# A change to a kernel

A Trainium2 kernel in Tile for eight cores. Each change is traced through the code before it is run; then its result is given, and at the end why.

## The inputs

From the reference program:

~~~python
kernel_name = 'mk_conv_attn_hybrid_d2_conv_nchw512_r2_37b21f'
~~~

The reference program's inputs, by name, type and shape, before any split over the cores:

~~~text
x: bfloat16 [16, 256, 32, 32]
L0_conv_Wq: bfloat16 [32, 256]
L0_conv_bq: bfloat16 [32]
L0_conv_Wk: bfloat16 [32, 256]
L0_conv_bk: bfloat16 [32]
L0_conv_Wv: bfloat16 [32, 256]
L0_conv_bv: bfloat16 [32]
L0_conv_Wo: bfloat16 [256, 32]
L0_conv_bo: bfloat16 [256]
L0_conv_gamma: bfloat16 [1]
L1_attn_K1_w: bfloat16 [256, 256]
L1_attn_K1_b: bfloat16 [256]
L1_attn_Q1_w: bfloat16 [256, 256]
L1_attn_K2_w: bfloat16 [256, 256]
L1_attn_K2_b: bfloat16 [256]
L1_attn_Q2_w: bfloat16 [256, 256]
L1_attn_V_w: bfloat16 [256, 256]
L1_attn_lambda_q1: bfloat16 [8, 1]
L1_attn_lambda_k1: bfloat16 [8, 1]
L1_attn_lambda_q2: bfloat16 [8, 1]
L1_attn_lambda_k2: bfloat16 [8, 1]
L1_attn_gn_w: bfloat16 [256]
L1_attn_gn_b: bfloat16 [256]
L1_attn_out_w: bfloat16 [256, 256]
L1_attn_out_b: bfloat16 [256]
L1_ffn_router: bfloat16 [256, 8]
L1_ffn_shared_gate: bfloat16 [256, 128]
L1_ffn_shared_up: bfloat16 [256, 128]
L1_ffn_shared_down: bfloat16 [128, 256]
L1_ffn_W_gate: bfloat16 [8, 256, 128]
L1_ffn_W_up: bfloat16 [8, 256, 128]
L1_ffn_W_down: bfloat16 [8, 128, 256]
~~~

## The kernel

This version passes the check below. Parts that the changes do not touch are left out, as marked.

~~~python
import concourse.bass as bass
from concourse import mybir
from concourse.kernels.custom_comms.operand import get_peer_info
from concourse.libnrt import PhysicalAddress
from concourse.replica_groups import logical_to_physical_core_id
BF = mybir.dt.bfloat16
F32 = mybir.dt.float32
I32 = mybir.dt.int32
AF = mybir.ActivationFunctionType
ALU = mybir.AluOpType
AX = mybir.AxisListType
NB = 2
C = 256
N = 1024
H = 8
E = 8
SCALE = 1.0 / (32.0 ** 0.5)
SAFE_SCORE = 60.0
QUIET = 4
def input_shard_spec():
    return {"x": (("core_a", "core_b", "hbm"), None, None, None)}
def kernel(tc, ins, outs):
    nc = tc.nc
    out = outs[0]
    V, S, G, T, D = nc.vector, nc.scalar, nc.gpsimd, nc.tensor, nc.sync
    from contextlib import ExitStack
    with ExitStack() as ctx:
        ctx.enter_context(nc.allow_low_precision(reason="bf16 activations"))
        W = ctx.enter_context(tc.tile_pool(name="w", bufs=1))
        A1 = ctx.enter_context(tc.tile_pool(name="act1", bufs=1))
        A2 = ctx.enter_context(tc.tile_pool(name="act2", bufs=2))
        P = ctx.enter_context(tc.tile_pool(name="ps", bufs=1, space=bass.MemoryType.PSUM))
        ET = mybir.EngineType
        with tc.manual_schedule(engines={ET.PE, ET.Activation, ET.DVE, ET.Pool}):
            body(tc, nc, ins, out, W, A1, A2, P, V, S, G, T, D)
def body(tc, nc, ins, out, W, A1, A2, P, V, S, G, T, D):
    cnt = [0]
    def nm(s):
        cnt[0] += 1
        return f"{s}{cnt[0]}"
    def wt(shape, dt=BF, name="w"):
        n = nm(name)
        return W.tile(shape, dt, name=n, tag=n)
    def psS():
        return P.tile([128, 1024], F32, name=nm("pS"), tag="S", bufs=3)
    fl = {"i": 0, "o": None, "hold": None, "tail": None}
    def psF():
        fl["i"] = fl["i"] ^ 1 if fl["o"] is None else fl["o"] ^ 1
        return P.tile([128, 512], F32, name=nm("pF"), tag=f"F{fl['i']}", bufs=1)[:]
    def psO():
        fl["o"] = (fl["i"] if fl["hold"] is None else fl["hold"]) ^ 1
        return P.tile([128, 512], F32, name=nm("pO"), tag=f"F{fl['o']}", bufs=1)
    def psG():
        if fl["tail"] is None:
            return psF()
        fl["tail"] = fl["tail"][1], fl["tail"][0]
        return fl["tail"][0]
    def pieces(ps_fn, start=0, width=512):
        n = 512
        for c in range(0, width, n):
            yield ps_fn()[:, 0:n], slice(start + c, start + c + n)
# ... lines 62 to 72 left out
    def row_bcast(ap, n):
        return ap.rearrange("(o c) -> o c", o=1).to_broadcast([128, n])
# ... lines 75 to 87 left out
    def col2(name):
        t = wt([128, 2])
        D.dma_start(out=t[:], in_=ins[name].rearrange("(m p) -> p m", p=128))
        return t
    wn = {}
    def load_w(n):
        t = A2.tile([128, 2, 256], BF, name="wn" + n, tag="a", bufs=10)
        D.dma_start(out=t[:], in_=ins[f"L1_attn_{n}_w"].rearrange("(m p) c -> p m c", p=128))
        wn[n] = t
# ... lines 97 to 104 left out
    lam_in = wt([128, 4, 8])
    for i, n in enumerate(("q1", "k1", "q2", "k2")):
        D.dma_start(out=lam_in[:, i, :], in_=row_bcast(ins["L1_attn_lambda_" + n].rearrange("a b -> (a b)"), 8))
    xt1 = wt([128, 2, N], name="x")
# ... lines 109 to 114 left out
    wu = wt([128, 9, 2, 128], name="wu")
    wd = wt([128, 9, 256], name="wd")
    for t, nsh, nex in ((wg, "gate", "W_gate"), (wu, "up", "W_up")):
        D.dma_start(out=t[:, 0, :, :], in_=ins["L1_ffn_shared_" + nsh].rearrange("(k p) h -> p k h", p=128))
        D.dma_start(out=t[:, 1:9, :, :].rearrange("p e k h -> p (e k) h"), in_=ins["L1_ffn_" + nex].rearrange("e (k p) h -> p (e k) h", p=128))
    D.dma_start(out=wd[:, 0, :], in_=ins["L1_ffn_shared_down"][:, :])
    D.dma_start(out=wd[:, 1:9, :], in_=ins["L1_ffn_W_down"].rearrange("e h c -> h e c"))
    ident = wt([128, 128], name="ident")
    G.memset(ident[:], 0.0)
# ... lines 124 to 151 left out
    def warm(n):
        if "t" not in wtile:
            wtile["t"] = P.tile([128, 512], F32, name=nm("pW"), tag="F1", bufs=1)
        for _ in range(n):
            T.matmul(wtile["t"][:], cen[:, 0, 0:128], cen[:].rearrange("p k c -> p (k c)"), start=True, stop=True)
    warm(13)
    pt = P.tile([128, 2048], BF, name="ptw", tag="S", bufs=3)
# ... lines 159 to 175 left out
    def prep_wo():
        pt = P.tile([128, 2048], BF, name="ptwo", tag="S", bufs=3)
        for m in range(2):
            T.transpose(pt[0:32, 128 * m:128 * m + 128], wo_n[:, m, :], ident[:])
        V.tensor_copy(woT[:], pt[0:32, 0:256].rearrange("p (m c) -> p m c", m=2))
        V.tensor_copy(wv32[:], wv_ext[:])
        V.tensor_reduce(womean[:], woTf, axis=AX.X, op=ALU.add)
        V.tensor_scalar(womean[:], womean[:], 1.0 / 256, None, ALU.mult)
        V.tensor_scalar(woTc[:], woTf, womean[:, 0:1], None, ALU.subtract)
        V.scalar_tensor_tensor(woTl[:], woTf, womean[:, 0:1], woTc[:], ALU.subtract, ALU.subtract)
# ... lines 186 to 190 left out
    def prep():
        for n in ("Q1", "K1", "V", "Q2", "K2", "out"):
            pt = psF().bitcast(BF) if n == "out" else psS()[:].bitcast(BF)
            for m in range(2):
                for k in range(2):
                    T.transpose(pt[:, 256 * k + 128 * m:256 * k + 128 * m + 128], wn[n][:, m, 128 * k:128 * k + 128], ident[:])
            t = wt([128, 2, 256], name="wT" + n)
            (V.tensor_copy if n == "out" else S.copy)(t[:], pt[:, 0:512].rearrange("p (k c) -> p k c", k=2))
            wT[n] = t
            yield
    def prep_lambda():
        l2 = wt([128, 2, 8], F32)
        lv = lam_in[:].rearrange("p (a b) h -> p a b h", b=2)
        V.tensor_tensor(l2[:], lv[:, :, 0, :], lv[:, :, 1, :], ALU.mult)
        S.activation(l2[:], l2[:], AF.Exp)
        V.tensor_tensor(neglam[:], l2[:, 1, :], l2[:, 0, :], ALU.subtract)
        V.tensor_scalar(neglam[:], neglam[:], -0.2, None, ALU.add)
    def prep_out():
        wom = wt([128, 2], F32)
        V.tensor_reduce(wom[:], wT["out"][:], axis=AX.X, op=ALU.add)
        V.tensor_scalar(wom[:], wom[:], 1.0 / 256, None, ALU.mult)
        for k in range(2):
            V.tensor_scalar(outTc[:, k, :], wT["out"][:, k, :], wom[:, k:k + 1], None, ALU.subtract)
        V.tensor_copy(outb32[:], outb[:])
        V.tensor_copy(gnw32[:], gnw[:])
        V.tensor_copy(outbc[:], center_cols(outb, psF))
        yield 0.0
    def small(shape, dt=F32, name="sm", bufs=4):
        return A2.tile(shape, dt, name=nm(name), tag=name + "_" + "_".join(map(str, shape)) + str(dt), bufs=bufs)
    def center_cols(col, ps_fn):
        ps = ps_fn()
        for m in range(2):
            for k in range(2):
                T.matmul(ps[:, m:m + 1], cen[:, k, 128 * m:128 * m + 128], col[:, k:k + 1], start=(k == 0), stop=(k == 1))
        return ps[:, 0:2]
    def rsqrt(v_in, n, eps, on_pool):
        if eps:
# ... lines 228 to 246 left out
    def tmp4(name):
        return A2.tile([128, 2, N], BF, name=nm(name), tag="tmp4", bufs=4)
    def ln_apply(tcen, dst, ps_fn, out):
        fill = ps_fn is psF
        sq = None if "sq" in out else tmp4("sq")
        def square(hf, m):
            sl = slice(512 * hf, 512 * hf + 512)
            if fill:
                G.tensor_tensor(sq[:, m, sl], tcen[:, m, sl], tcen[:, m, sl], ALU.mult)
            else:
                S.activation(sq[:, m, sl], tcen[:, m, sl], AF.Square)
        def inv_std(hs):
            n = 4 * len(hs)
            ps = ps_fn()
            for j in range(n):
                for k in range(2):
                    c = 512 * hs[0] + 128 * j
                    T.matmul(ps[:, j:j + 1], sq[:, k, c:c + 128], ones_col[:], start=(j == 0 and k == 0), stop=(j == n - 1 and k == 1), skip_group_check=True)
            r = rsqrt(ps[:, 0:n], n, 1e-5, not fill)
            hi = small([128, n], BF, name="rhi")
            V.tensor_copy(hi[:], r)
# ... lines 268 to 270 left out
        def scale(hf, hi, lo, j0):
            for pb, sl in pieces(ps_fn, 512 * hf):
                n = (sl.stop - sl.start) // 128
                for j in range(n):
                    o = pb[:, 128 * j:128 * j + 128]
                    jj = sl.start // 128 - j0 + j
                    T.matmul(o, hi[:, jj:jj + 1].to_broadcast([128, 128]), ident[:], start=True, stop=False, skip_group_check=True)
                    T.matmul(o, lo[:, jj:jj + 1].to_broadcast([128, 128]), ident[:], start=False, stop=True, skip_group_check=True)
                for m in range(2):
                    V.tensor_tensor(dst[:, m, sl], tcen[:, m, sl], pb, ALU.mult)
        if fill and "sq" not in out:
            for hf in range(2):
                for m in range(2):
                    square(hf, m)
            yield 5.4
        if fill or "sq" in out:
# ... lines 287 to 291 left out
            for hf in range(2):
                scale(hf, hi, lo, 0)
                yield 0.4
        else:
            for m in range(2):
                square(0, m)
# ... lines 298 to 309 left out
    def stage_l0(b, ps_fn):
        x = x_sb[b]
        pk = ps_fn()
        for rr in range(4):
            for k in range(2):
                T.matmul(pk[:, 0:256], wkpad[:, k, rr, :], x[:, k, 256 * rr:256 * rr + 256], start=(rr == 0 and k == 0), stop=(rr == 3 and k == 1))
        kt = A2.tile([128, 8, 32], F32, name=nm("kt"), tag="kt")
        V.tensor_scalar(kt[:].rearrange("p j d -> p (j d)"), pk[:, 0:256], bk4[:, 0:1], None, ALU.add)
# ... lines 318 to 323 left out
        qt = A2.tile([128, 8, 32], F32, name=nm("qt"), tag="qt")
# ... lines 325 to 337 left out
        at = small([32, 32], F32, name="l0at")
        V.transpose(at[:], a[:])
        yield 3.5
        m1 = A2.tile([32, 257], BF, name=nm("m1"), tag="m1")
        m1l = A2.tile([32, 256], BF, name=nm("m1l"), tag="m1l")
# ... lines 343 to 350 left out
        wc = A2.tile([128, 2, 256], BF, name=nm("weffc"), tag="weffc", bufs=1)
        wcl = A2.tile([128, 2, 256], BF, name=nm("weffl"), tag="weffl", bufs=1)
        wp = A2.tile([128, 2, 256], BF, name=nm("weff"), tag="weff")
# ... lines 354 to 366 left out
        beff = A2.tile([128, 2], F32, name=nm("beff"), tag="beff")
# ... lines 368 to 374 left out
        tcn = A2.tile([128, 2, N], F32, name=nm("tcen"), tag="tcen")
        st[b].update(beff=beff, tcen=tcn)
        for hf in range(2):
            for m in range(2):
                ms = slice(128 * m, 128 * m + 128)
                for pc, sl in pieces(ps_fn, 512 * hf):
                    fl["hold"] = fl["i"]
                    for wi, w_ in enumerate((wc, wcl)):
                        for k in range(2):
                            T.matmul(pc, w_[:, k, ms], x[:, k, sl], start=(wi == 0 and k == 0), stop=(wi == 1 and k == 1))
                        if wi == 0 and ps_fn is psF:
                            yield 0.0
                    fl["hold"] = None
                    V.tensor_scalar(tcn[:, m, sl], pc, beffc[:, m:m + 1], None, ALU.add)
                    yield 0.0
        for k in range(2):
            ks = slice(128 * k, 128 * k + 128)
            pe = psF()[:, 0:256]
            T.matmul(pe, m1[:, ks], woTf, start=True, stop=False, skip_group_check=True)
            T.matmul(pe[:, ks], ident[:], ident[:], start=False, stop=True, skip_group_check=True)
            V.tensor_copy(wp[:, k, :], pe)
        st[b].update(weff=wp)
        yield 1.4
    def stage_proj(b, ps_fn):
        xn = tmp4("xn")
        qk = {}
        for n in ("Q1", "K1", "Q2", "K2"):
            qk[n] = A2.tile([128, 2, N], BF, name=nm(n), tag="p" + n)
        v = vone[b]
        st[b].update(qk=qk)
        ln = ln_apply(st[b]["tcen"], xn, ps_fn, {})
        order = [("K1", 0, 1), ("Q2", 0, 0), ("K2", 0, 0), ("V", 0), ("V", 1), ("V", 2), ("V", 3), ("K2", 0, 1),
                 ("Q1", 0, 1), ("Q2", 0, 1), ("Q1", 1, 0), ("K1", 1, 0), ("K1", 1, 1), ("Q2", 1, 0), ("K2", 1, 0), ("K2", 1, 1), ("Q1", 1, 1), ("Q2", 1, 1)]
        first = [("Q1", 0, 0), ("K1", 0, 0)]
        if ps_fn is psF:
            yield from ln
            order = first + order
        else:
            next(ln)
            yield
            next(ln)
            for item in first:
                one(b, item, xn, ps_fn)
            yield
            yield from ln
        for item in order:
            one(b, item, xn, psF)
            yield 0.0
    def one(b, item, xn, ps_fn):
        qk, v = st[b]["qk"], vone[b]
        n = item[0]
        if n == "V":
            for jj in range(2):
# ... lines 428 to 431 left out
                V.tensor_copy(v[:, j, :, 0:32], pp.rearrange("p (h d) -> p h d", h=H))
        else:
            _, m, hf = item
            t = qk[n]
            for pp, sl in pieces(ps_fn, 512 * hf):
                for k in range(2):
                    T.matmul(pp, wT[n][:, k, 128 * m:128 * m + 128], xn[:, k, sl], start=(k == 0), stop=(k == 1))
                if ps_fn is not psF:
                    if n[0] == "K":
                        S.activation(t[:, m, sl], pp, AF.Identity, bias=kb32[n][:, m:m + 1])
                    else:
                        S.copy(t[:, m, sl], pp)
                elif n[0] == "K":
                    V.tensor_scalar(t[:, m, sl], pp, kb[n][:, m:m + 1], None, ALU.add)
                else:
                    V.tensor_copy(t[:, m, sl], pp)
        ready.add((b,) + item)
# ... lines 449 to 455 left out
    def stage_bound():
        cols = wt([128, 8], F32, name="bndc")
        for i in range(4):
            n, m = str(i // 2 + 1), i % 2
            ms = slice(128 * m, 128 * m + 128)
            pg = psF()
            for z, w_ in enumerate((wT["Q" + n], wT["K" + n])):
                for k in range(2):
                    T.matmul(pg[:, 128 * z:128 * z + 128], w_[:, k, ms], w_[:, k, ms], start=(k == 0), stop=(k == 1))
            gq = A2.tile([128, 128], F32, name=nm("gq"), tag="gq", bufs=1)
            gk = A2.tile([128, 128], F32, name=nm("gk"), tag="gk", bufs=1)
# ... lines 467 to 486 left out
        yield 3.0
        one = wt([128, 1], F32, name="bndu")
        V.memset(one[:], 1.0)
        pc = psF()
        T.matmul(pc[0:1, 0:1], ok[:], one[:], start=True, stop=True)
        V.tensor_copy(safe[:], pc[0:1, 0:1])
        yield 0.5
    def attn_by_max(b):
        qk, v = st[b]["qk"], vone[b]
        o = A2.tile([128, 8, C], BF, name=nm("o"), tag="o")
        st[b]["o"] = o
        for h in range(H):
            hg, rows = h // 4, slice(32 * (h % 4), 32 * (h % 4) + 32)
            for qt in range(8):
                outs_ = []
                for n in ("1", "2"):
                    ps = psS()
                    for z in range(2):
                        T.matmul(ps[:, 512 * z:512 * z + 512], qk["Q" + n][rows, hg, 128 * qt:128 * qt + 128], qk["K" + n][rows, hg, 512 * z:512 * z + 512], start=True, stop=True)
                    m = small([128, 1], name="smax")
                    V.tensor_reduce(m[:], ps[:], axis=AX.X, op=ALU.max, negate=True)
                    V.tensor_scalar(m[:], m[:], SCALE, None, ALU.mult)
                    a = A2.tile([128, 1024], BF, name=nm("a"), tag="a", bufs=10)
                    S.activation(a[:], ps[:], AF.Exp, scale=SCALE, bias=m[:, 0:1])
                    pt = psF().bitcast(BF)
                    for kt in range(8):
                        T.transpose(pt[:, 128 * kt:128 * kt + 128], a[:, 128 * kt:128 * kt + 128], ident[:])
                    at = A2.tile([128, 1024], BF, name=nm("a"), tag="a", bufs=10)
# ... lines 515 to 523 left out
                    V.tensor_scalar(t[:], po[:, 0:32], r[:, 0:1], None, ALU.mult)
                    outs_.append(t)
                V.tensor_tensor(o[:, qt, 32 * h:32 * h + 32], outs_[0][:], outs_[1][:], ALU.add)
        for hg in range(2):
            for qc in range(4):
                landed[b, hg, qc] = 0.0
    def attn(b):
        qk, v = st[b]["qk"], vone[b]
        o = A2.tile([128, 8, C], BF, name=nm("o"), tag="o")
        st[b]["o"] = o
        units = [(hg, qc, s, kp) for hg in range(2) for qc in range(4) for s in range(2) for kp in range(4)]
        live = {}
        def scores(u):
# ... lines 537 to 539 left out
            yield (b, "K" + n, hg, kp // 2)
            qq, kk = (qk["Q1"], qk["K1"]) if s == 0 else (qk["Q2"], qk["K2"])
            ps = [psS(), psS()]
            for k2 in range(2):
                kt = 2 * kp + k2
                for h in range(4):
                    T.matmul(ps[h // 2][:].rearrange("p (h k q) -> p h k q", h=2, k=2)[:, h % 2, k2, :],
                             kk[32 * h:32 * h + 32, hg, 128 * kt:128 * kt + 128],
                             qq[32 * h:32 * h + 32, hg, 256 * qc:256 * qc + 256], start=True, stop=True)
            aa = []
            for hp in range(2):
                a = A2.tile([128, 2, 2, 256], BF, name=nm("a"), tag="a", bufs=10)
                S.activation(a[:].rearrange("p h k q -> p (h k q)"), ps[hp][:], AF.Exp, scale=SCALE)
                aa.append(a)
            live[u] = aa
        def av(u):
# ... lines 556 to 562 left out
            for h in range(4):
                for k2 in range(2):
                    for qt in range(2):
                        first = kp == 0 and h == 0 and k2 == 0 and qt == 0
                        last = kp == 3 and h == 3 and k2 == 1 and qt == 1
                        T.matmul(pov[:, qt, h, :], aa[h // 2][:, h % 2, k2, 128 * qt:128 * qt + 128], v[:, 2 * kp + k2, 4 * hg + h, :],
                                 start=first, stop=last, skip_group_check=True)
            if kp < 3:
                return
            r = small([128, 2, 4], name="den")
            V.reciprocal(r[:], pov[:, :, :, 32])
            if s == 0:
                live["o1"] = A2.tile([128, 2, 4, 32], F32, name=nm("o1"), tag="o1", bufs=2)
                V.tensor_tensor(live["o1"][:], pov[:, :, :, 0:32], r[:].rearrange("p a (h o) -> p a h o", o=1).to_broadcast([128, 2, 4, 32]), ALU.mult)
            else:
                V.tensor_tensor(r[:], r[:], neglam[:, 4 * hg:4 * hg + 4].rearrange("p (o h) -> p o h", o=1).to_broadcast([128, 2, 4]), ALU.mult)
                o2 = A2.tile([128, 2, 4, 32], F32, name=nm("o2"), tag="o2", bufs=2)
                V.tensor_tensor(o2[:], pov[:, :, :, 0:32], r[:].rearrange("p a (h o) -> p a h o", o=1).to_broadcast([128, 2, 4, 32]), ALU.mult)
                (V if (b, hg, qc) == (1, 1, 3) else G).tensor_tensor(o[:, 2 * qc:2 * qc + 2, 128 * hg:128 * hg + 128],
                                live["o1"][:].rearrange("p a h d -> p a (h d)"), o2[:].rearrange("p a h d -> p a (h d)"), ALU.add)
                landed[b, hg, qc] = clock[0] + 2.8
            fl["o"], fl["i"] = None, fl["o"]
        yield from scores(0)
        n = len(units)
        for u in range(n):
            if u + 1 < n:
                yield from scores(u + 1)
            if u % 4 == 3:
                todo = [u - 3, u - 2]
            elif u % 4 == 0 and u:
                todo = [u - 2, u - 1]
            else:
                todo = []
            yield not todo
# ... lines 597 to 601 left out
    def stage_gn(b, k, ps_fn):
        o = st[b]["o"]
        if k == 0:
            st[b].update(oT=A2.tile([128, 2, N], BF, name=nm("oT"), tag="oT"), wA=A2.tile([128, 2, 256], BF, name=nm("wA"), tag="wA"),
                         wAc=A2.tile([128, 2, 256], BF, name=nm("wAc"), tag="wAc"), bc=A2.tile([128, 2], BF, name=nm("bc"), tag="bc"))
        oT, wA, wAc, bc = (st[b][n] for n in ("oT", "wA", "wAc", "bc"))
        stt = small([128, 4, 6], name="bst")
        for qc in range(4):
# ... lines 610 to 612 left out
            for j in range(2):
                T.transpose(ptv[:, 128 * j:128 * j + 128], o[:, 2 * qc + j, 128 * k:128 * k + 128], ident[:])
            if fl["tail"] is None:
                V.tensor_copy(oT[:, k, 256 * qc:256 * qc + 256], ptv[:, 0:256])
                V.bn_stats(stt[:, qc, :], oT[:, k, 256 * qc:256 * qc + 256])
            else:
                V.bn_stats(stt[:, qc, :], ptv[:, 0:256])
                S.copy(oT[:, k, 256 * qc:256 * qc + 256], ptv[:, 0:256])
# ... lines 621 to 631 left out
        V.scalar_tensor_tensor(var[:], ge[:, 0:1], ge[:, 2:3], ge[:, 1:2], ALU.mult, ALU.add)
        tail = fl["tail"] is not None
        rs = rsqrt(var[:], 1, 0, tail)
        yield 2.4
# ... lines 636 to 641 left out
    def stage_post(b, ps_fn):
# ... lines 643 to 647 left out
        biasc = A2.tile([128, 2], F32, name=nm("biasc"), tag="biasc")
# ... lines 649 to 653 left out
        bias = A2.tile([128, 2], F32, name=nm("bias"), tag="bias")
        V.tensor_tensor(bias[:], outb32[:], pb[:, 0:2], ALU.subtract)
        yield 1.2
        btot = A2.tile([128, 2], F32, name=nm("btot"), tag="btot")
# ... lines 658 to 661 left out
        for hf in range(2):
            for m in range(2):
# ... lines 664 to 667 left out
                sl = slice(512 * hf, 512 * hf + 512)
                (G if m else V).tensor_tensor(info["sq"][:, m, sl], tcn[:, m, sl], tcn[:, m, sl], ALU.mult)
                V.tensor_copy(thi[:, m, sl], tcn[:, m, sl])
                G.tensor_tensor(tlo[:, m, sl], tcn[:, m, sl], thi[:, m, sl], ALU.subtract)
                yield 1.8 if hf and m else 0.0
        xn2 = A2.tile([128, 2, N], BF, name=nm("xn2"), tag="xn2", bufs=1)
        yield from ln_apply(tcn, xn2, ps_fn, info)
        st[b].update(btot=btot, xn2=xn2)
        yield from router(b, ps_fn, thi, tlo, info["r"], False)
    def router(b, ps_fn, thi, tlo, rinv, tail):
# ... lines 678 to 680 left out
        for j in range(8):
            for i_, t_ in enumerate((thi, tlo)):
                for k in range(2):
                    T.matmul(pr[:, 8 * j:8 * j + 8], t_[:, k, 128 * j:128 * j + 128], rout[:, k, :], start=(j == 0 and i_ == 0 and k == 0),
                             stop=(j == 7 and i_ == 1 and k == 1), skip_group_check=True)
            if j == 3 and not tail:
                fl["hold"] = fl["i"]
                yield 0.0
                fl["hold"] = None
        for hf in range(2):
            V.tensor_tensor(lg[:, 4 * hf:4 * hf + 4, :], pr[:, 32 * hf:32 * hf + 32].rearrange("p (j e) -> p j e", e=8),
# ... lines 692 to 700 left out
        if tail:
            th = A2.tile([128, 8, 8], F32, name=nm("rth"), tag="rth", bufs=1)
            S.activation(th[:], ex[:], AF.Tanh, scale=0.5)
        else:
            S.activation(ex[:], ex[:], AF.Exp)
        sel = small([128, 8, 8], name="rsel", bufs=2)
        V.tensor_tensor(sel[:], lg[:], top[:, :, 1:2].to_broadcast([128, 8, 8]), ALU.is_ge)
        yield 1.0
        if tail:
            V.tensor_scalar(ex[:], th[:], -1.0, 1.0, ALU.mult, ALU.add)
            V.reciprocal(ex[:], ex[:])
            yield
            V.scalar_tensor_tensor(ex[:], th[:], 1.0, ex[:], ALU.add, ALU.mult)
        den = small([128, 8], name="rden")
        V.tensor_reduce(den[:], ex[:], axis=AX.X, op=ALU.add)
# ... lines 716 to 721 left out
        cw = A2.tile([128, 8, 8], BF, name=nm("cw"), tag="cw")
# ... lines 723 to 725 left out
    def base_start(b):
        x, oT, wA, wp = (x_sb[b],) + tuple(st[b][k] for k in ("oT", "wA", "weff"))
        st[b]["bps"] = [psS(), psS()]
        for m in range(2):
            for hf in range(2):
                sl = slice(512 * hf, 512 * hf + 512)
                for k in range(2):
                    T.matmul(st[b]["bps"][m][:, sl], wp[:, k, 128 * m:128 * m + 128], x[:, k, sl], start=(k == 0), stop=False, skip_group_check=True)
            yield
        for m in range(2):
            for hf in range(2):
                sl = slice(512 * hf, 512 * hf + 512)
                T.matmul(st[b]["bps"][m][:, sl], wA[:, 0, 128 * m:128 * m + 128], oT[:, 0, sl], start=False, stop=False, skip_group_check=True)
            yield
    def post_tail(b):
# ... lines 741 to 743 left out
        def bias_of(w_, c):
            for m in range(2):
                for k in range(2):
                    T.matmul(pa[:, c + m:c + m + 1], w_[:, k, 128 * m:128 * m + 128], bc[:, k:k + 1], start=(k == 0), stop=(k == 1))
        bias_of(outTc, 0)
        py = {}
        toks = [(0, 256), (256, 256), (512, 512)]
        def cols(t):
            return slice(toks[t][0], toks[t][0] + toks[t][1])
        def proj(t, m):
            py[t, m] = psF()[:, 0:toks[t][1]]
            for k in range(2):
                T.matmul(py[t, m], wAc[:, k, 128 * m:128 * m + 128], oT[:, k, cols(t)], start=(k == 0), stop=(k == 1))
        biasc = A2.tile([128, 2], F32, name=nm("biasc"), tag="biasc")
        V.tensor_tensor(biasc[:], outbc[:], pa[:, 0:2], ALU.subtract)
        sq, thi, tlo = tmp4("sq"), tmp4("thi"), tmp4("tlo")
        xn2 = A2.tile([128, 2, N], BF, name=nm("xn2"), tag="xn2", bufs=1)
        base = [[A2.tile([128, 512], F32, name=nm("base"), tag="a", bufs=10) for hf in range(2)] for m in range(2)]
        def resid(t, m):
            V.scalar_tensor_tensor(tcn[:, m, cols(t)], py[t, m], biasc[:, m:m + 1], tcn[:, m, cols(t)], ALU.add, ALU.add)
            S.activation(sq[:, m, cols(t)], tcn[:, m, cols(t)], AF.Square)
        inv = small([128, 8], name="rinv")
        def inv_std(t, v):
            c, n = toks[t][0], toks[t][1] // 128
            for j in range(n):
                for k in range(2):
                    T.matmul(v[:, j:j + 1], sq[:, k, c + 128 * j:c + 128 * j + 128], ones_col[:], start=(k == 0), stop=(k == 1), skip_group_check=True)
            ve = small([128, n], name="rs")
            V.tensor_scalar(ve[:], v[:, 0:n], 1e-5, None, ALU.add)
            G.tensor_tensor(inv[:, c // 128:c // 128 + n], ve[:], mhalf[:, 0:n], ALU.pow)
        def hilo(t):
            c, n = toks[t][0] // 128, toks[t][1] // 128
            hi = small([128, n], BF, name="rhi")
            V.tensor_copy(hi[:], inv[:, c:c + n])
            lo = small([128, n], BF, name="rlo")
            V.tensor_tensor(lo[:], inv[:, c:c + n], hi[:], ALU.subtract)
            return hi, lo
        def spread(t, hl):
            pb = psF()[:, 0:toks[t][1]]
            for j in range(toks[t][1] // 128):
                for i, w_ in enumerate(hl):
                    T.matmul(pb[:, 128 * j:128 * j + 128], w_[:, j:j + 1].to_broadcast([128, 128]), ident[:], start=(i == 0), stop=(i == 1), skip_group_check=True)
            return pb
        def scale(t, pb):
            for m in range(2):
                V.tensor_tensor(xn2[:, m, cols(t)], tcn[:, m, cols(t)], pb, ALU.mult)
        def base_end(m):
            for hf in range(2):
                sl = slice(512 * hf, 512 * hf + 512)
                T.matmul(bps[m][:, sl], wA[:, 1, 128 * m:128 * m + 128], oT[:, 1, sl], start=False, stop=True, skip_group_check=True)
        def split_hi(hf, m):
            sl = slice(512 * hf, 512 * hf + 512)
            S.copy(thi[:, m, sl], tcn[:, m, sl])
        def split_lo(hf):
            for m in range(2):
                sl = slice(512 * hf, 512 * hf + 512)
                G.tensor_tensor(tlo[:, m, sl], tcn[:, m, sl], thi[:, m, sl], ALU.subtract)
        def base_out(m):
            for hf in range(2):
                S.activation(base[m][hf][:], bps[m][:, 512 * hf:512 * hf + 512], AF.Identity, bias=btot[:, m:m + 1])
        wtile["t"] = pa
        proj(0, 0)
        proj(0, 1)
        resid(0, 0)
        resid(0, 1)
        proj(1, 0)
        base_end(0)
        inv_std(0, pv)
        warm(2)
        proj(1, 1)
        resid(1, 0)
        resid(1, 1)
        bias_of(wT["out"], 2)
        base_end(1)
        hl = hilo(0)
        pb = spread(0, hl)
        bias = A2.tile([128, 2], F32, name=nm("bias"), tag="bias")
        V.tensor_tensor(bias[:], outb32[:], pa[:, 2:4], ALU.subtract)
        btot = A2.tile([128, 2], F32, name=nm("btot"), tag="btot")
        V.tensor_tensor(btot[:], bias[:], st[b]["beff"][:], ALU.add)
        base_out(0)
        base_out(1)
        scale(0, pb)
        proj(2, 0)
        inv_std(1, pv[:, 8:16])
        resid(2, 0)
        def rest():
            split_hi(0, 0)
            split_hi(0, 1)
            split_lo(0)
            proj(2, 1)
            resid(2, 1)
            hl = hilo(1)
            yield
            scale(1, spread(1, hl))
            inv_std(2, psF())
            yield
            split_hi(1, 0)
            hl = hilo(2)
            yield
            scale(2, spread(2, hl))
            split_hi(1, 1)
            split_lo(1)
            yield
        st[b].update(xn2=xn2, base=base, rest=rest(), router=router(b, psF, thi, tlo, [inv[:, 0:4], inv[:, 4:8]], True))
    def ffn_out(b, hf, hh, ps_fn):
        x, oT, wA, wp, btot = (x_sb[b],) + tuple(st[b][k] for k in ("oT", "wA", "weff", "btot"))
        yo = A2.tile([128, 2, 2, 256], BF, name=nm("yo"), tag="yo", bufs=3)
        yout[2 * b + hf] = yo
        for m in range(2):
            ms = slice(128 * m, 128 * m + 128)
            for py, sl in pieces(ps_fn, 512 * hf):
                fl["hold"] = fl["i"]
                for k in range(2):
                    T.matmul(py, wp[:, k, ms], x[:, k, sl], start=(k == 0), stop=False)
                for k in range(2):
                    T.matmul(py, wA[:, k, ms], oT[:, k, sl], start=False, stop=False)
                for e in range(9):
                    T.matmul(py, wd[:, e, ms], hh[:, :, e, :], start=False, stop=(e == 8))
                    if ps_fn is psF and e % 2 == 0 and e < 8:
                        yield 0.0
                fl["hold"] = None
                if fl["tail"] is None:
                    V.tensor_scalar(yo[:, :, m, :], py.rearrange("p (q c) -> p q c", q=2), btot[:, m:m + 1], None, ALU.add)
                else:
                    S.activation(yo[:, :, m, :], py.rearrange("p (q c) -> p q c", q=2), AF.Identity, bias=btot[:, m:m + 1])
                yield 0.0
    def halves(ap):
        return ap.rearrange("p (q c) -> p q c", q=2)
    def bcast_cw(b, ps_fn):
        cw = st[b]["cw"]
        cwT = A2.tile([8, N], BF, name=nm("cwT"), tag="cwT", bufs=1)
        for hf in range(2):
            for pc, sl in pieces(ps_fn, 512 * hf):
                for c in range(sl.start, sl.stop, 128):
                    T.matmul(pc[0:8, c - sl.start:c - sl.start + 128], cw[:, c // 128, :], ident[:], start=True, stop=True)
                V.tensor_copy(cwT[:, sl], pc[0:8, :])
            D.dma_start(out=cwd[b, hf], in_=cwT[:, 512 * hf:512 * hf + 512])
            yield 1.0
    def load_cb(b, hf):
        r = []
        for q in range(2):
            cb = A2.tile([128, 4, 512], BF, name=nm("cb"), tag="tmp4", bufs=4)
            D.dma_start(out=cb[:], in_=cwd[b, hf, 4 * q:4 * q + 4].rearrange("(o e) n -> o e n", o=1).to_broadcast([128, 4, 512]))
            r += [cb[:, e, :] for e in range(4)]
        return r
    def stage_ffn_fill(b, ps_fn, ship):
        xn2 = st[b]["xn2"]
        yield from bcast_cw(b, ps_fn)
        for hf in range(2):
            sl = slice(512 * hf, 512 * hf + 512)
            cb = load_cb(b, hf)
            hh = A2.tile([128, 2, 9, 256], BF, name=nm("hh"), tag="hh", bufs=1)
            for e in range(9):
                g = A2.tile([128, 512], BF, name=nm("g"), tag="g", bufs=3)
                for pg, cs in pieces(ps_fn, 512 * hf):
                    for k in range(2):
                        T.matmul(pg, wg[:, e, k, :], xn2[:, k, cs], start=(k == 0), stop=(k == 1))
                    V.tensor_copy(g[:, cs.start - 512 * hf:cs.stop - 512 * hf], pg)
                th = A2.tile([128, 512], F32, name=nm("th"), tag="th", bufs=2)
                S.activation(th[:], g[:], AF.Tanh, scale=0.5)
                yield 0.0
                gu = A2.tile([128, 512], BF, name=nm("gu"), tag="gu", bufs=2)
                for pu, cs in pieces(ps_fn, 512 * hf):
                    for k in range(2):
                        T.matmul(pu, wu[:, e, k, :], xn2[:, k, cs], start=(k == 0), stop=(k == 1))
                    rl = slice(cs.start - 512 * hf, cs.stop - 512 * hf)
                    V.scalar_tensor_tensor(gu[:, rl], g[:, rl], 0.5, pu, ALU.mult, ALU.mult)
                if e == 0:
                    V.scalar_tensor_tensor(hh[:, :, e, :], halves(th[:]), 1.0, halves(gu[:]), ALU.add, ALU.mult)
                else:
                    gt = A2.tile([128, 512], BF, name=nm("gt"), tag="gt", bufs=2)
                    V.scalar_tensor_tensor(gt[:], th[:], 1.0, gu[:], ALU.add, ALU.mult)
                    G.tensor_tensor(hh[:, :, e, :], halves(gt[:]), halves(cb[e - 1]), ALU.mult)
                yield 0.0
            yield from ffn_out(b, hf, hh, ps_fn)
            for qh in range(2):
                ship(2 * b + hf, qh, yout[2 * b + hf])
            yield 0.0
    def stage_ffn_tail(b, ship):
        xn2, base, rt = (st[b][k] for k in ("xn2", "base", "router"))
        hall = A2.tile([128, 2, 9, 256], BF, name=nm("hh"), tag="hh", bufs=1)
        slots = {}
        for q in range(4):
            if q < 2:
                slots[q] = [hall[:, q, 4 * i:min(4 * i + 4, 9), :] for i in range(3)]
            else:
                slots[q] = [A2.tile([128, 4, 256], BF, name=nm("hq"), tag="a", bufs=10)[:] for i in range(3)]
        yo = [A2.tile([128, 2, 2, 256], BF, name=nm("yo"), tag="yo", bufs=3) for _ in range(2)]
        cbs = {}
        def gate(q, p0):
            sl = slice(256 * q, 256 * q + 256)
            n = min(2, 9 - p0)
            p = psS()[:].rearrange("p (z e q) -> p z e q", z=2, e=2)
            for z, w_ in enumerate((wg, wu)):
                for i in range(n):
                    for k in range(2):
                        T.matmul(p[:, z, i, :], w_[:, (p0 + i + 1) % 9, k, :], xn2[:, k, sl], start=(k == 0), stop=(k == 1))
            g = A2.tile([128, 2, 256], BF, name=nm("g"), tag="g", bufs=3)
            S.activation(g[:, 0:n, :], p[:, 0, 0:n, :], AF.Silu)
            V.tensor_tensor(slots[q][p0 // 4][:, p0 % 4:p0 % 4 + n, :], g[:, 0:n, :], p[:, 1, 0:n, :], ALU.mult)
        def spread_cw(q, p0):
            cw = st[b]["cw"]
            pc = psF()
            for i in range(2):
                for j in range(2):
                    T.matmul(pc[:, 256 * i + 128 * j:256 * i + 128 * j + 128], cw[:, 2 * q + j, p0 + i:p0 + i + 1].to_broadcast([128, 128]), ident[:], start=True, stop=True)
            if p0 % 4 == 0:
                cbs[q, p0 // 4] = A2.tile([128, 4, 256], BF, name=nm("cq"), tag="a", bufs=10)
            S.copy(cbs[q, p0 // 4][:, p0 % 4:p0 % 4 + 2, :], pc.rearrange("p (e c) -> p e c", e=2))
        def weigh(q, i):
            V.tensor_tensor(slots[q][i], slots[q][i], cbs[q, i][:], ALU.mult)
        def outs_(q, ship):
            hf, cl = q // 2, slice(256 * (q % 2), 256 * (q % 2) + 256)
            ps = [psF()[:, 0:256] for m in range(2)]
            for es in ((range(0, 4), range(4, 9)) if q == 3 else (range(9),)):
                for m in range(2):
                    for e in es:
                        T.matmul(ps[m], wd[:, (e + 1) % 9, 128 * m:128 * m + 128], slots[q][e // 4][:, e % 4, :], start=(e == 0), stop=(e == 8))
            for m in range(2):
                V.tensor_tensor(yo[hf][:, q % 2, m, :], ps[m], base[m][hf][:, cl], ALU.add)
                if q == 3:
                    ship(2 * b + 1, 1, yo[1], (m,))
            if q < 3:
                ship(2 * b + hf, q % 2, yo[hf])
        rest = st[b]["rest"]
        gate(0, 0)
        next(rest)
        gate(0, 2)
        next(rest)
        gate(0, 4)
        next(rest)
        gate(0, 6)
        next(rest)
        gate(0, 8)
        gate(1, 0)
        for q, p in ((1, 2), (1, 4), (1, 6), (1, 8), (2, 0), (2, 2)):
            gate(q, p)
            next(rt)
        gate(2, 4)
        run(rt)
        def half(q, i):
            spread_cw(q, 4 * i)
            spread_cw(q, 4 * i + 2)
        gate(2, 6)
        half(0, 0)
        gate(2, 8)
        weigh(0, 0)
        half(0, 1)
        half(1, 0)
        gate(3, 0)
        weigh(0, 1)
        weigh(1, 0)
        outs_(0, ship)
        half(1, 1)
        half(2, 0)
        gate(3, 2)
        weigh(1, 1)
        weigh(2, 0)
        outs_(1, ship)
        half(2, 1)
        half(3, 0)
        gate(3, 4)
        weigh(2, 1)
        half(3, 1)
        weigh(3, 0)
        outs_(2, ship)
        gate(3, 6)
        weigh(3, 1)
        gate(3, 8)
        outs_(3, ship)
    yout = {}
    cwd = nc.dram_tensor("cwd", [NB, 2, 8, 512], BF)
    recvs = [nc.dram_tensor(f"recv{i}", [4, 2, 8, 2, 128, 256], BF) for i in range(2)]
    recv = recvs[0]
    outv = out.rearrange("(r b) (m p) (f h) w -> b f m p r (h w)", b=2, m=2, f=2)
    def send(cc, sem, blk, qh, yo, ms, recv):
        mm = slice(ms[0], ms[-1] + 1)
        for arm in tc.SwitchCoreId([mybir.EngineType.Pool], n=128):
            base = arm.logical - arm.logical % 8
            r = arm.logical % 8
            if r == 0:
                tot = 0
                for q in range(1, 8):
                    src = PhysicalAddress.from_phys(logical_to_physical_core_id(base + q, arm.node_id_4), node_id=arm.node_id_4)
                    tot += bin(peer_mask(src, arm.pa)).count("1")
                cc.wait_entry_barrier(synchronizes=[])
                cc.wait_inc(sem, tot, acquire=[recv[blk, qh, 1:8, mm]])
            else:
                dst = PhysicalAddress.from_phys(logical_to_physical_core_id(base, arm.node_id_4), node_id=arm.node_id_4)
                cc.remote_dma(recv[blk, qh, r, mm].rearrange("m p c -> p m c"), yo[:, qh, mm], remote_sem=sem,
                              pid=dst.pnc, routing_id=dst.rid, dma_engine_mask=peer_mask(arm.pa, dst))
    def store(blk, qh, yo, ms, recv):
        b, hf = blk // 2, blk % 2
        cs = slice(256 * qh, 256 * qh + 256)
        mm = slice(ms[0], ms[-1] + 1)
        D.dma_start(out=outv[b, hf, mm, :, 0, cs].rearrange("m p c -> p m c"), in_=yo[:, qh, mm, :])
        D.dma_start(out=outv[b, hf, mm, :, 1:8, cs].rearrange("m p r c -> (m p) r c"), in_=recv[blk, qh, 1:8, mm].rearrange("r m p c -> (m p) r c"))
    def chain(*gs):
        for g in gs:
            yield from g()
    def run(*gens):
        gens = list(gens)
        while gens:
            for g in list(gens):
                try:
                    next(g)
                except StopIteration:
                    gens.remove(g)
    class Fill:
        def __init__(self, *streams):
            self.gens, self.at = list(streams), [0.0] * len(streams)
            self.gap, self.last = 0.8, -9.0
            self.mid = None
            self.order = list(range(len(streams)))
        def step(self, i):
            v = next(self.gens[i], "over")
            if v == "over":
                self.at[i] = 1e12
                return False
            self.mid = i if fl["hold"] is not None else None
            self.at[i] = clock[0] + (0.9 if v == "wait" else v or 0.0)
            return v != "wait"
        def any_step(self):
            for i in self.order if self.mid is None else [self.mid]:
                if self.at[i] <= clock[0] + 0.1 and self.step(i):
                    self.last = clock[0]
                    return
        def offer(self, room):
            clock[0] += 0.92
            if room and clock[0] >= self.last + self.gap:
                self.any_step()
        def need(self, key):
            while key not in ready:
                if self.mid is not None:
                    self.step(self.mid)
                    continue
                for i in reversed(range(len(self.gens))):
                    if self.step(i):
                        break
        def over(self):
            return min(self.at) >= 1e12
    def weave(main, fill, side=iter(())):
        for what in main:
            if isinstance(what, tuple):
                fill.need(what)
            else:
                fill.offer(what)
                next(side, None)
    def after(what, gen):
        while what not in ready:
            yield "wait"
        yield from gen()
    def note(key, gen):
        yield from gen()
        ready.add(key)
    l0 = stage_l0(0, psS)
    pr = prep()
    next(l0)
    next(l0)
    prep_wo()
    next(pr)
    next(pr)
    warm(1)
    next(l0)
    next(pr)
    V.tensor_scalar(gbo[:], bo_c[:], gam[:, 0:1], None, ALU.mult)
    V.tensor_scalar(gboc[:], center_cols(bo_c, psS), gam[:, 0:1], None, ALU.mult)
    warm(5)
    next(l0)
    next(pr)
    warm(3)
    next(l0)
    next(l0)
    next(pr)
    warm(4)
    next(l0)
    warm(1)
    for _ in range(3):
        next(l0)
    for n in ("K1", "K2"):
        V.tensor_copy(kb32[n][:], kb[n][:])
    proj0 = stage_proj(0, psS)
    next(proj0)
    next(l0)
    prep_lambda()
    warm(3)
    next(proj0)
    next(proj0)
    def rest0():
        for v in proj0:
            yield v
        for _ in pr:
            yield 0.0
        yield from prep_out()
        for v in l0:
            yield v
    left = [128]
    def mark(b, g, midway=None):
        for i, v in enumerate(g):
            if i == 128 and midway:
                midway()
            if b == 1 and not isinstance(v, tuple):
                left[0] -= 1
                v = v and (left[0] >= QUIET or fill.mid is not None)
            yield v
        ready.add((b, "end"))
    cms = []
    def open_cc():
        cm = tc.collective(replica_groups=[list(range(8))], shared_outs=[r[:] for r in recvs], sems=17)
        cms.append(cm)
        cms.append(cm.__enter__())
        yield 0.0
    def ship(blk, qh, yo, ms=(0, 1), again=0):
        cc, rcv = cms[1], recvs[again]
        send(cc, cc.sems[9 * again + 2 * blk + qh + (ms == (1,))], blk, qh, yo, ms, rcv)
        with tc.If(pid == 0):
            store(blk, qh, yo, ms, rcv)
    def slow_down():
        fill.gap = 1.0
        yield "wait"
    proj1 = stage_proj(1, psF)
    def proj1a():
        for v in proj1:
            yield v
            if (1, "Q2", 0, 1) in ready:
                break
        ready.add("proj1a")
    fill = Fill(chain(lambda: stage_gn(0, 0, psG), lambda: note("gn0", lambda: stage_gn(0, 1, psG)), lambda: stage_gn(1, 0, psG), lambda: stage_gn(1, 1, psG)),
                chain(rest0, slow_down, lambda: stage_l0(1, psF), proj1a, lambda: after((0, "end"), open_cc), lambda: after("gn0", lambda: stage_post(0, psF)),
                      lambda: stage_ffn_fill(0, psF, ship)),
                after("proj1a", lambda: chain(lambda: proj1, stage_bound)))
    wtile.clear()
    weave(mark(0, attn(0)), fill)
    fill.gap = 0.8
    weave(mark(1, attn(1), lambda: fill.order.sort(key=(0, 2, 1).index)), fill)
    n_safe = nc.values_load(safe[0:1, 0:1], min_val=0, max_val=128)
    wtile.clear()
    clock[0] = 1e9
    gt = psS()
    fl["tail"] = gt[:, 0:512], gt[:, 512:1024]
    bs = base_start(1)
    dum = small([1, 1], name="dum")
# ... lines 1187 to 1198 left out
    post_tail(1)
    stage_ffn_tail(1, ship)
    fl["tail"] = None
    with tc.If(n_safe < 128):
        for b in range(NB):
# ... lines 1204 to 1208 left out
            run(stage_post(b, psF))
            run(stage_ffn_fill(b, psF, lambda *a: ship(*a, again=1)))
    cms[0].__exit__(None, None, None)
def peer_mask(src, dst):
    return get_peer_info(src, dst).peer_dma_mask
~~~

## The check

Each version is built for the chip and then run in the instruction-level simulator with its race detector on. The run must end, and the outputs must be finite and agree with the reference within bounds. A version can fail by a data race, a semaphore race, a deadlock, NaN or inf, wrong values, a read of memory that it has not written, or a refusal by the build. The simulator fills memory that was never written with NaN and refuses most reads of bytes that still belong to an earlier tile. Tile gives a tile its slot at its first write; tiles of one tag take their slots in the order in which the code first writes them, while other ready work may be reordered; a deadlock over slots is found when the kernel is built.

## Change 1, to the kernel above

~~~diff
--- before.py
+++ after.py
@@ -955,17 +955,24 @@
             V.tensor_tensor(slots[q][i], slots[q][i], cbs[q, i][:], ALU.mult)
         def outs_(q, ship):
             hf, cl = q // 2, slice(256 * (q % 2), 256 * (q % 2) + 256)
-            ps = [psF()[:, 0:256] for m in range(2)]
-            for es in ((range(0, 4), range(4, 9)) if q == 3 else (range(9),)):
-                for m in range(2):
-                    for e in es:
-                        T.matmul(ps[m], wd[:, (e + 1) % 9, 128 * m:128 * m + 128], slots[q][e // 4][:, e % 4, :], start=(e == 0), stop=(e == 8))
+            one = psF()
+            ps = [one[:, 256 * m:256 * m + 256] for m in range(2)] if q < 3 else [one[:, 0:256], psF()[:, 0:256]]
+            order = [(m, e) for es in ((range(0, 4), range(4, 9)) if q == 3 else (range(9),)) for m in range(2) for e in es]
+            for n, (m, e) in enumerate(order):
+                T.matmul(ps[m], wd[:, (e + 1) % 9, 128 * m:128 * m + 128], slots[q][e // 4][:, e % 4, :], start=(e == 0), stop=(e == 8), skip_group_check=True)
+                if q < 3 and n % 4 == 1 and n < 16:
+                    fl["i"] = bank[0]
+                    spread_cw(q + 1, 2 * (n // 4))
+                if n == 0:
+                    bank[0] = fl["i"]
+            fl["i"] = bank[0]
             for m in range(2):
                 V.tensor_tensor(yo[hf][:, q % 2, m, :], ps[m], base[m][hf][:, cl], ALU.add)
                 if q == 3:
                     ship(2 * b + 1, 1, yo[1], (m,))
             if q < 3:
                 ship(2 * b + hf, q % 2, yo[hf])
+        bank = [None]
         rest = st[b]["rest"]
         gate(0, 0)
         next(rest)
@@ -982,35 +989,28 @@
             next(rt)
         gate(2, 4)
         run(rt)
-        def half(q, i):
-            spread_cw(q, 4 * i)
-            spread_cw(q, 4 * i + 2)
         gate(2, 6)
-        half(0, 0)
+        spread_cw(0, 0)
         gate(2, 8)
+        spread_cw(0, 2)
+        gate(3, 0)
         weigh(0, 0)
-        half(0, 1)
-        half(1, 0)
-        gate(3, 0)
+        spread_cw(0, 4)
+        spread_cw(0, 6)
+        gate(3, 2)
         weigh(0, 1)
+        outs_(0, ship)
         weigh(1, 0)
-        outs_(0, ship)
-        half(1, 1)
-        half(2, 0)
-        gate(3, 2)
+        gate(3, 4)
         weigh(1, 1)
+        outs_(1, ship)
         weigh(2, 0)
-        outs_(1, ship)
-        half(2, 1)
-        half(3, 0)
-        gate(3, 4)
+        gate(3, 6)
         weigh(2, 1)
-        half(3, 1)
+        outs_(2, ship)
         weigh(3, 0)
-        outs_(2, ship)
-        gate(3, 6)
+        gate(3, 8)
         weigh(3, 1)
-        gate(3, 8)
         outs_(3, ship)
     yout = {}
     cwd = nc.dram_tensor("cwd", [NB, 2, 8, 512], BF)
~~~

### Trace

1. The diff, hunk by hunk.
 - `outs_`: for q < 3 both halves m now share one `psF()` tile (columns 0:256 and 256:512 of one F bank). q == 3 still takes two banks.
 - `outs_`: matmuls run through a list `order`. After n = 1, 5, 9, 13 it calls `spread_cw(q + 1, 2 * (n // 4))`, steered by `fl["i"]` and a new `bank` list. `skip_group_check=True` is added.
 - `bank = [None]` is created before the driver sequence.
 - Driver: `half` is removed. Only q = 0 is spread explicitly. `gate(3, 0)` to `gate(3, 8)`, the `weigh` calls and the `outs_` calls are reordered. Touched: pool tags F0, F1, S, g and "a" (`bufs=10`, holding `base`, `hq`, `cq`).

2. Names and closures. `bank` is assigned before the first `outs_` call, so the closure resolves. Inside `outs_`, `bank[0]` is read at n = 1 and written at n = 0 of the same call. At n = 0 the first condition is false (0 % 4 is 0), so the read never sees None. For q = 3 the value after two `psF()` calls is stored and restored unchanged.

3. Indices of the spreads. n = 1, 5, 9, 13 gives n // 4 = 0, 1, 2, 3, so p0 = 0, 2, 4, 6. That covers the eight experts of q + 1, with `cbs[q+1, 0]` made at p0 = 0 and `cbs[q+1, 1]` at p0 = 4. For q = 2 the next is 3, so cw columns `2 * 3 + 1 = 7` stay inside 8. The explicit calls cover (0,0), (0,2), (0,4), (0,6). Every `weigh(q, i)` follows its two spreads in code order: `weigh(1, 0)` after `outs_(0)`, `weigh(2, 0)` after `outs_(1)`, `weigh(3, 0)` after `outs_(2)`. No `cbs` key is missing.

4. Sharing one bank between two accumulation groups: does the second start flag destroy the first half? For q < 3 `es` is one `range(9)`, so order is m = 0 e = 0..8, then m = 1 e = 0..8. The Trainium skill's PSUM page says a starting matmul clears only the written bits of the bank and leaves data, and that the harm falls on a group still open. Group m = 0 has issued its e = 8 matmul before m = 1 starts, and matmuls complete in program order. Columns are disjoint. The result of half 0 survives. For q = 3 the groups interleave, but there they use separate banks. That suspicion is closed by `if q < 3 else [one[:, 0:256], psF()[:, 0:256]]`.

5. Do the spreads land in the accumulator's bank? Say `one` is in F0, so `fl["i"]` = 0 and `bank[0]` = 0. Before each spread, `fl["i"] = bank[0]`, so `psF()` flips to F1 (with `fl["o"]` None after attention). All four spreads of one call use F1, never F0. F1 has `bufs=1`, so spread k + 1 cannot write until the `S.copy` of spread k has read its tile. That is a PE wait on ACT in the middle of the accumulation. On its own it ends as soon as ACT's copy can run. The next question is whether that copy can always run.

6. What the copy waits for. `cbs[q, p0 // 4] = A2.tile([128, 4, 256], BF, name=nm("cq"), tag="a", bufs=10)` takes a slot at its first write, the `S.copy` at p0 = 0 or 4. Tag "a" in the tail holds four `base` tiles, three `hq` tiles for q = 2, three for q = 3, and the `cq` tiles. Releases: a `cq` by its `weigh`; `base[m][0]` by the adds of `outs_(1)` (it reads columns 256:512 there); `hq` of q = 2 by `outs_(2)`.

7. Census under the old sequence, as a check of the method.
 - base 4, hq20, hq21 = 6; cq00 = 7; hq22 = 8; weigh(0,0) = 7; cq01 = 8; cq10 = 9; gate(3,0) writes hq30 = 10.
 - weigh(0,1), weigh(1,0) = 8; cq11 = 9; cq20 = 10; weigh(1,1), weigh(2,0) = 8; outs_(1) releases two base tiles = 6.
 - cq21 = 7, cq30 = 8, and gate(3,4) writes hq31 = 9. The maximum is 10, exactly the buffer count.

8. Census under the new sequence.
 - base 4, hq20 (gate(2,0)), hq21 (gate(2,4)) = 6; cq00 = 7; gate(2,8) hq22 = 8; gate(3,0) hq30 = 9; weigh(0,0) = 8.
 - cq01 = 9; weigh(0,1) = 8.
 - outs_(0): cq10 at n = 1 makes 9; cq11 at n = 9 makes 10. It just fits.
 - weigh(1,0) = 9; gate(3,4) first writes hq31 = 10; weigh(1,1) = 9.
 - outs_(1): cq20 at n = 1 makes 10; cq21 at n = 9 needs an eleventh slot.
 
 Live at that moment: base[0][0], base[1][0], base[0][1], base[1][1], hq20, hq21, hq22, hq30, hq31, cq20. That is ten.

9. Can one of the ten be freed before the copy into cq21?
 - cq20 is freed by `weigh(2, 0)`, issued on DVE after the adds of `outs_(1)`.
 - hq20 to hq22 are freed by the matmuls of `outs_(2)`, hq30 and hq31 by `outs_(3)`.
 - base[0][1] and base[1][1] need q = 2 and q = 3.
 - base[0][0] and base[1][0] are freed earliest, by `V.tensor_tensor(yo[hf][:, q % 2, m, :], ps[m], base[m][hf][:, cl], ALU.add)` of `outs_(1)`, after its matmuls.

10. Can those adds run first, with the copy merely late? The m = 1 group ends at n = 17, and both groups are one tile. Between n = 9 and n = 17 the PE stream holds `spread_cw(2, 6)` at n = 13. Its `psF()` takes the same one-buffer bank as `spread_cw(2, 4)`, so its matmul needs the copy into cq21 to have read that bank. PE is listed in `manual_schedule`, so its stream keeps the written order. Even the m = 0 add, ready in data after n = 8, would not fully avoid the jam: it follows in DVE order `weigh(1, 1)`, and could free base[0][0] only if the dependency on `one` were split by half. The skill's collision rule guards by bank and quadrant, and the add reads the bank while later matmuls write it.

11. Correction to step 10 on the m = 0 add: the add is issued after all eighteen matmuls and all four spreads in code. Tracked by bank within one tensor, its read of `one` follows the m = 1 matmuls as well. So base[0][0] is not free ahead of n = 17. The cycle is: copy into cq21 waits for a base slot; the slot waits for the adds; the adds wait for n = 17; n = 17 stands behind `spread_cw(2, 6)` on PE; that spread waits for the copy into cq21.

12. Remaining places. S banks: gates use `psS()` one at a time, consumed by ACT and DVE, with no new hold. `ship` calls keep their order for blocks 2 and 3, and their semaphores are untouched. `weigh` in place before `outs_(q)` holds for all q. Operands are of the same kinds as before (PE from SBUF to PSUM, ACT and DVE from PSUM). Some lines of `post_tail` are left out; they cannot reduce the ten tiles counted from printed lines.

13. Weighing. The numerics of the shared bank hold and the indices hold. The slot demand of eleven against `bufs=10` arises on every schedule, since PE, ACT and DVE keep the written order, and moving `gate(3, 4)` ahead of `outs_(1)` while both q = 2 `cq` tiles are written inside it causes it. The forecast is that the build finds a slot deadlock on tag "a" at the second `cq` of q = 2.

Verdict before the run: it deadlocks (chance of passing: 5 in 100).

### Result

The version deadlocked.

~~~text
concourse.bass_interp.DeadlockException: Deadlock detected!
Tile cq1165_7009 (needed by I-7010, InstTensorCopy from kernel.py::953) is waiting for a slot of tag 'a' of pool 'act2' (bufs=10); all of that tag's slots are held by base1068_6358, base1069_6359, base1070_6360, base1071_6361, cq1162_6988, hq1086_6432, hq1087_6433, hq1088_6434, hq1089_6435, hq1090_6436.
Tile pF1166_7015 (needed by I-7016, InstMatmult from kernel.py::950) is waiting for a slot of tag 'F0' of pool 'ps' (bufs=1); all of that tag's slots are held by pF1164_7004.
If the tiles on a line above must be live at the same time, raise bufs= for their tag or give some of them another tag.
Core 0, ins I-7017, InstMatmult from kernel.py::950 deadlocked waiting for instruction I-7016, InstMatmult from kernel.py::950 to start in instruction I-7017
Core 0, ins I-7018, InstMatmult from kernel.py::950 deadlocked waiting for instruction I-7016, InstMatmult from kernel.py::950 to start in instruction I-7018
Core 0, ins I-7020, InstTensorCopy from kernel.py::953 deadlocked waiting for instruction I-7019, InstMatmult from kernel.py::950 to complete in instruction I-7020
Core 0, ins I-7020, InstTensorCopy from kernel.py::953 deadlocked waiting for instruction I-7016, InstMatmult from kernel.py::950 to complete in instruction I-7020
Core 0, ins I-7020, InstTensorCopy from kernel.py::953 deadlocked waiting for instruction I-7017, InstMatmult 
~~~

## Trying a fix

Steps 8 to 11 hold: cq1165_7009 is cq21; its ten holders are four base, cq1162_6988 and hq1086 to hq1090. Matmul I-7016 is `spread_cw(2, 6)`, blocked on F0 by pF1164_7004. `gate(3, 4)` must claim hq31 only after `outs_(1, ship)` releases two base tiles.

~~~diff
--- before.py
+++ after.py
@@ -1002,7 +1002,7 @@
         outs_(0, ship)
         weigh(1, 0)
-        gate(3, 4)
         weigh(1, 1)
         outs_(1, ship)
+        gate(3, 4)
         weigh(2, 0)
         gate(3, 6)
~~~

Eight tiles are live after `weigh(1, 1)`; cq20 and cq21 make ten. The adds release two, so hq31 makes nine. In `outs_(2, ship)` the demand peaks at nine, and its matmuls release three tiles for hq32. Two gates now follow `outs_(1, ship)` back to back on tag S, but their readers stand ahead of later waits. A hidden fault in the shared bank is the remaining, smaller risk. Chance of passing: 90 in 100.

The patched version passed the check.

The run confirms that `gate(3, 4)` after `outs_(1, ship)` closes the deadlock for the check; the patched version was not run on a chip. It cures the fault and keeps the spreads inside the loops. Given up: that gate's work ahead of `outs_(1, ship)`. "must claim hq31 only after" is too strong; cq21 written after the adds would also do. Tag "a" still peaks at ten, without slack.

## Why change 1 failed

The rule, from the code and the message: a slot must be releasable without an instruction that is held up by the one waiting for it, whether it is queued behind the waiter or behind something that waits for the waiter. The kernel before the change also peaked at ten tiles on tag "a". It was protected because it spread outside the matmul loop and wrote the second `cq` of q = 2 only after `outs_(1, ship)`, whose adds could then run first. It also wrote hq31 after those adds. The change moved `gate(3, 4)` ahead of them, which made the second `cq` of q = 2 the eleventh tile.

On a chip. The build stops while the instructions are being ordered, so no program exists and nothing reaches a chip.

The trace in hindsight. The forecast was right. Step 8's census decided it, and steps 9 to 11 named the cycle that the message prints; recounted, these hold. Step 10's "so its stream keeps the written order" guessed what `manual_schedule` does, and step 11 assumed bank tracking of `one`. The message bears both out only so far: later matmuls stood behind the blocked one, and no `base` was freed in time. Step 5's F1 was an example; in `outs_(1, ship)`, the call that jammed, the run had the spreads in F0. The patched version left the shared bank as it was and passed, which agrees with step 4.

To carry over. When a tile's first write moves ahead of a release, as when producers move into the middle of another stage's matmul loop, recount the live tiles of each shared tag at every first write. Where no slot is free, check that the next release does not need an instruction held up by the waiter, directly or through another queue.
